# A change to a kernel

A Trainium2 kernel in Tile for eight cores. Each change is traced through the code before it is run; then its result is given, and at the end why.

## The inputs

From the reference program:

~~~python
kernel_name = 'mk_hybrid_d1_jaxref_r8_1b6fe1'
~~~

The reference program's inputs, by name, type and shape, before any split over the cores:

~~~text
L0_attn_a_hidden_states: bfloat16 [8, 256, 256]
L0_attn_a_q_a_w: bfloat16 [192, 256]
L0_attn_a_q_a_ln_w: bfloat16 [192]
L0_attn_a_q_a_ln_b: bfloat16 [192]
L0_attn_a_q_b_w: bfloat16 [2048, 192]
L0_attn_a_q_rope_w: bfloat16 [1024, 192]
L0_attn_a_kv_a_w: bfloat16 [128, 256]
L0_attn_a_kv_a_ln_w: bfloat16 [64]
L0_attn_a_kv_a_ln_b: bfloat16 [64]
L0_attn_a_kv_b_w: bfloat16 [4096, 64]
L0_attn_a_o_w: bfloat16 [256, 2048]
L0_attn_b_W_in: bfloat16 [1024, 256]
L0_attn_b_conv_w: bfloat16 [512, 512]
L0_attn_b_W_x: bfloat16 [160, 512]
L0_attn_b_W_dt: bfloat16 [512, 128]
L0_attn_b_b_dt: bfloat16 [512]
L0_attn_b_D: bfloat16 [512]
L0_attn_b_W_out: bfloat16 [256, 512]
L0_ffn_gate_cp: bfloat16 [2033]
L0_ffn_up_cp: bfloat16 [2033]
L0_ffn_down_cp: bfloat16 [2033]
~~~

## The kernel

This version passes the check below. Parts that the changes do not touch are left out, as marked.

~~~python
import math
import ml_dtypes
import numpy as np
import concourse.bass as bass
from concourse import mybir
from concourse.masks import make_identity
F32 = mybir.dt.float32
BF = mybir.dt.bfloat16
AF = mybir.ActivationFunctionType
ALU = mybir.AluOpType
NCORES = 8
NT = 8
NS = 5
N_CP = 2033
N_SAMPLES = 262144
EPS = 1e-5
SCALE = 1.0 / math.sqrt(192.0)
ALLAX = ("core_a", "core_b", "hbm")
def input_shard_spec():
    return {
        "L0_attn_a_hidden_states": (ALLAX, None, None),
        "L0_attn_a_q_b_w": (ALLAX, None),
        "L0_attn_a_q_rope_w": (ALLAX, None),
        "L0_attn_a_kv_b_w": (ALLAX, None),
        "L0_attn_a_o_w": (None, ALLAX),
        "L0_attn_b_W_in": (None, "hbm"),
        "L0_attn_b_conv_w": (("core_a", "core_b"), None),
        "L0_attn_b_D": (("core_a", "core_b"),),
        "L0_attn_b_W_out": (ALLAX, None),
    }
def _spline_table():
# ... lines 32 to 39 left out
    taps = np.stack([np.clip(i + k - 1, 0, N_CP - 1) - (254 * core + 2 * p - 3) for k in range(4)])
    low = np.clip(taps.min(0).reshape(NCORES, 128, 2, 128).min(-1), 0, NT - NS)
    beta = np.zeros((NCORES, 128, 2, NS, 128), np.float64)
    for k in range(4):
        tap = taps[k] - low[core, p, half]
        assert tap.min() >= 0 and tap.max() < NS
        np.add.at(beta, (core, p, half, tap, col), w[k])
    mask = (low[..., None] == np.arange(4)).astype(np.float64)
    bf = ml_dtypes.bfloat16
    return beta.reshape(NCORES * 128, 2 * NS * 128).astype(bf), mask.reshape(NCORES * 128, 8).astype(bf)
def _rope_tables():
    inv = 1.0 / 10000.0 ** (np.arange(0, 64, 2, dtype=np.float32) / 64)
    fr = np.outer(np.arange(256, dtype=np.float32), inv)
    emb = np.concatenate([fr, fr], -1)
    cos, sin = np.cos(emb), np.sin(emb)
    sgn = np.concatenate([-np.ones(32), np.ones(32)])
    ssin = sin * sgn
    cq = np.concatenate([cos.T, cos.T], 0)
    sq = np.concatenate([ssin.T, ssin.T], 0)
    ck = np.concatenate([cos[:128], cos[128:]], 1)
    sk = np.concatenate([ssin[:128], ssin[128:]], 1)
    bf = ml_dtypes.bfloat16
    return np.concatenate([cq, sq], 1).astype(bf), np.concatenate([ck, sk], 1).astype(bf)
class _Op:
    def __init__(self, eng, dur, fn, deps, bank, frees, prio):
        self.eng, self.dur, self.fn, self.deps, self.bank, self.frees, self.prio = eng, dur, fn, deps, bank, frees, prio
        self.end = self.val = self.held = None
class _Plan:
    def __init__(self, banks, fill):
        self.ops, self.free, self.banks, self.fill = [], {}, {k: 0.0 for k in banks}, fill
    def op(self, eng, dur, fn, *deps, bank=False, frees=None, prio=0, ahead=0.0):
        o = _Op(eng, dur, fn, deps, bank, frees, prio)
        o.ahead = ahead
        self.ops.append(o)
        return o
    def start(self, o):
        t = self.free.get(o.eng, 0.0)
        for d in o.deps:
            if isinstance(d, tuple):
                if d[0].end is None:
                    return None
                t = max(t, d[0].end + d[1])
            else:
                t = max(t, d)
        if o.bank:
            if not self.banks:
                return None
            t = max(t, min(self.banks.values()))
        return t
    def run(self):
        while self.ops:
            _, t, _, i = min((t - o.ahead, t, o.prio, i) for i, o in enumerate(self.ops) for t in (self.start(o),) if t is not None)
            o = self.ops.pop(i)
            gap = t - self.free.get("T", 0.0)
            if o.eng == "T" and self.fill and gap > 0.3:
                idle = [k for k, f in self.banks.items() if f <= self.free.get("T", 0.0)]
                if len(idle) > 1:
                    self.fill(idle[-1], int(gap * 3.4))
            if o.bank:
                o.held = min(self.banks, key=self.banks.get)
                del self.banks[o.held]
                o.val = o.fn(o.held)
            else:
                o.val = o.fn()
            o.end = t + o.dur
            self.free[o.eng] = o.end
            if o.frees is not None:
                self.banks[o.frees.held] = o.end + 0.15
def kernel(tc, ins, outs):
    nc = tc.nc
    I = {k.replace("L0_", ""): v for k, v in ins.items()}
    out = outs[0]
    V, S, G, T = nc.vector, nc.scalar, nc.gpsimd, nc.tensor
    ENG = mybir.EngineType
    beta_np, shift_np = _spline_table()
    beta_d = nc.inline_tensor(beta_np, name="beta_tab")
    shift_d = nc.inline_tensor(shift_np, name="shift_tab")
    rq_np, rk_np = _rope_tables()
    ropeq_d = nc.inline_tensor(rq_np, name="ropeq_tab")
    ropek_d = nc.inline_tensor(rk_np, name="ropek_tab")
    zero_d = nc.inline_tensor(np.zeros((4, 15), ml_dtypes.bfloat16), name="zero_tab")
    cpd = nc.dram_tensor("cp_pad", [3 * 2048 + 15], BF)
    with tc.sbuf_pool(name="wp", bufs=1) as W, tc.sbuf_pool(name="wk", bufs=2) as K, \
            tc.psum_pool(name="ps", bufs=1) as PS, tc.manual_schedule():
        def st(shape, dt, name):
            return W.tile(shape, dt, name=name)
        def bank(i, dt=F32):
            return PS.tile([128, 512] if dt == F32 else [128, 1024], dt, name="b%d" % i, tag="b%d" % i, bufs=1)
# ... lines 128 to 130 left out
        qa = st([96, 8, 256], BF, "qa")
        vs = st([128, 256], BF, "vs")
        va = st([128, 8, 256], BF, "va")
        fs = st([128, 768], BF, "fs")
        fa = st([128, 8, 768], BF, "fa")
        bs = st([128, 384], BF, "bs")
        ba = st([128, 8, 384], BF, "ba")
        os_ = st([128, 2, 256], BF, "os")
# ... lines 139 to 148 left out
        qlb = st([96, 2], BF, "qlb")
        klw = st([128, 1], BF, "klw")
        klb = st([128, 1], BF, "klb")
        cw = st([128, 3, NT], BF, "cw")
        shift = st([128, 2, 4], BF, "shift")
# ... lines 154 to 173 left out
        make_identity(nc, ident[:])
        for m, nm in enumerate(("ffn_gate_cp", "ffn_up_cp", "ffn_down_cp")):
            G.dma_start(out=cpd[15 + 2048 * m:15 + 2048 * m + N_CP].rearrange("(o n) -> o n", o=1), in_=I[nm].rearrange("(o n) -> o n", o=1))
        G.dma_start(out=bass.AP(cpd, 0, [[2048, 4], [1, 15]]), in_=zero_d[:, :])
# ... lines 178 to 204 left out
        def rstd_pow(mv):
            ve = K.tile([128, 1], F32, name="ve")
            V.tensor_scalar(ve[:], mv[:, 1:2], EPS, None, op0=ALU.add)
            rs = K.tile([128, 1], F32, name="rs")
            G.tensor_tensor(rs[:], ve[:], mhalf[:], op=ALU.pow)
            return rs
        def rstd_sqrt(mv, n):
            sd = K.tile([128, n], F32, name="sd%d" % n)
            S.activation(sd[:], mv[:, :, 1], AF.Sqrt, bias=epst[:])
            rs = K.tile([128, n], F32, name="rq%d" % n)
            V.reciprocal(rs[:], sd[:])
            return rs
        def stats(src, dst):
            s6 = K.tile([128, 6], F32, name="s6")
            V.bn_stats(s6[:], src)
            V.bn_aggr(dst, s6[:])
        with tc.collective(replica_groups=[list(range(NCORES))],
                           shared_outs=[qa[:], va[:], fa[:], ba[:], oa[0][:], oa[1][:], ra[:]], sems=7) as cc:
            def bcast(i, dst, src):
                inc = cc.remote_dma_broadcast_einops(dst, src, remote_sem=cc.sems[i], repeat="R p f -> S p R f")
                cc.wait_inc(cc.sems[i], inc, acquire=[dst])
            def busy(n):
                pz = bank(3)
                for _ in range(n):
                    T.matmul(pz[:], lhsT=ident[:], rhs=x[:].rearrange("p b h -> p (b h)"), start=True, stop=True)
            pr = bank(4, BF)
            for c in range(2):
                for k in range(2):
                    T.transpose(pr[0:96, c * 256 + k * 128:c * 256 + k * 128 + 128], qrw[:, c * 96:c * 96 + 96], perm[:, k * 128:k * 128 + 128])
            S.activation(rs_[:].rearrange("p c f -> p (c f)"), pr[0:96, 0:512], AF.Copy)
            bcast(6, ra[:], rs_[:].rearrange("p c f -> p (c f)"))
            mvx = st([128, 2, 2], F32, "mvx")
# ... lines 237 to 242 left out
            for c in range(2):
                for h in range(2):
                    T.matmul(pa[0:96, c * 128 + h * 64:c * 128 + h * 64 + 64], lhsT=qbw[:, h, c * 96:c * 96 + 96],
                             rhs=kvbw[:, 2 * h, :], start=True, stop=True)
            S.activation(qs[:].rearrange("p c f -> p (c f)"), pa[0:96, 0:256], AF.Copy)
            bcast(0, qa[:], qs[:].rearrange("p c f -> p (c f)"))
            G.dma_start(out=klw[0:64, :], in_=I["attn_a_kv_a_ln_w"].rearrange("(p o) -> p o", o=1))
            G.dma_start(out=klb[0:64, :], in_=I["attn_a_kv_a_ln_b"].rearrange("(p o) -> p o", o=1))
            G.dma_start(out=dvec[:], in_=I["attn_b_D"].rearrange("(p o) -> p o", o=1))
            G.dma_start(out=wo[:], in_=I["attn_b_W_out"][:, :])
# ... lines 253 to 258 left out
            for hb in range(2):
                for c in range(2):
                    T.transpose(pw[:, hb * 320 + c * 96:hb * 320 + c * 96 + 96], qaw[:, c, hb * 128:hb * 128 + 128], ident[0:96, 0:96])
                T.transpose(pw[:, hb * 320 + 192:hb * 320 + 320], kvaw[:, hb * 128:hb * 128 + 128], ident[:])
            S.activation(wat[:].rearrange("p a b -> p (a b)"), pw[:, 0:640], AF.Copy)
            xt = st([128, 2, 256], BF, "xt")
            for b in range(2):
# ... lines 266 to 288 left out
            sq = K.tile([128, 2], F32, name="sdq")
# ... lines 290 to 292 left out
            sk_ = K.tile([128, 2], F32, name="sdk")
            S.activation(sk_[:], mvk[:, :, 1], AF.Sqrt, bias=epst[:])
            rq = K.tile([128, 2], F32, name="rqq")
            V.reciprocal(rq[:], sq[:])
            nmq = K.tile([128, 1], F32, name="nmq")
# ... lines 298 to 304 left out
            rk = K.tile([128, 2], F32, name="rqk")
            V.reciprocal(rk[:], sk_[:])
            nmk = K.tile([128, 2], F32, name="nmk")
            V.scalar_tensor_tensor(out=nmk[:], in0=mvk[:, :, 0], scalar=-1.0, in1=rk[:], op0=ALU.mult, op1=ALU.mult)
            for b in range(2):
                S.activation(kc[:, b, 128:192], plk[:, b * 128:b * 128 + 64], AF.Identity, scale=rk[:, b:b + 1], bias=nmk[:, b:b + 1])
            owt = st([128, 2, 256], BF, "owt")
            qt = st([96, 2, 256], BF, "qt")
            V.tensor_scalar(qt[:, 0, :], pq[0][0:96, 0:256], qlf[:, 0:1], qlf[:, 2:3], op0=ALU.mult, op1=ALU.add)
            S.activation(qt[:, 1, :], pq[1][0:96, 0:256], AF.Identity, scale=qlf[:, 1:2], bias=qlf[:, 3:4])
            S.activation(kc[:, :, 0:64], kc[:, :, 128:192], AF.Copy)
            S.activation(warm[:], ones[:], AF.Exp)
            busy(2)
# ... lines 318 to 320 left out
            k1 = K.tile([128, 2, 64], BF, name="k1")
            k2 = K.tile([128, 2, 64], BF, name="k2")
            V.tensor_tensor(k1[:], pkv[:, :, 64:128], ck, op=ALU.mult)
            V.tensor_tensor(k2[:, :, 0:32], pkv[:, :, 96:128], sk[:, :, 0:32], op=ALU.mult)
            V.tensor_tensor(k2[:, :, 32:64], pkv[:, :, 64:96], sk[:, :, 32:64], op=ALU.mult)
            V.tensor_tensor(kc[:, :, 64:128], k1[:], k2[:], op=ALU.add)
            def key_affine():
                for e in range(2):
                    h = slice(64 * e, 64 * e + 64)
                    for i, v in enumerate((klw, klb)):
                        V.tensor_copy(kle[h, 2 * e + i:2 * e + i + 1], v[0:64, :])
            dg = st([128, 2, NS, 3, 128], BF, "dg")
            cws = st([128, 2, 4, NS * 3], BF, "cws")
            cwh = st([128, 2, 2, NS * 3], BF, "cwh")
            cwb = st([128, 2, NS * 3], BF, "cwb")
            def windows():
                for hb in range(2):
                    for k in range(4):
                        G.tensor_tensor(cws[:, hb, k, :].rearrange("p (j m) -> p j m", m=3), cw[:, :, k:k + NS].rearrange("p m j -> p j m"),
                                        shift[:, hb, k:k + 1].unsqueeze(2).to_broadcast([128, NS, 3]), op=ALU.mult)
                G.tensor_tensor(cwh[:], cws[:, :, 0:2, :], cws[:, :, 2:4, :], op=ALU.add)
                G.tensor_tensor(cwb[:], cwh[:, :, 0, :], cwh[:, :, 1, :], op=ALU.add)
            def diagonals(hb):
                G.affine_select(out=dg[:, hb, :, :, :].rearrange("p j m r -> p (j m) r"),
                                in_=cwb[:, hb, :].unsqueeze(2).to_broadcast([128, NS * 3, 128]),
                                compare_op=ALU.is_equal, fill=0.0, base=0, pattern=[[0, NS * 3], [-1, 128]], channel_multiplier=1)
            windows()
            diagonals(0)
            kt = st([128, 2, 256], BF, "kt")
            def keys(plan):
                def tr(k):
                    pk = bank(k, BF)
                    for e in range(2):
                        for b in range(2):
                            T.transpose(pk[:, e * 256 + b * 128:e * 256 + b * 128 + 128], kc[:, b, e * 64:e * 64 + 128], ident[:])
                    return pk
                a = plan.op("V", 0.28, key_affine, 0.7, prio=-0.5)
                t = plan.op("T", 0.27, tr, 0.9, bank=True, prio=0)
                e0 = plan.op("V", 0.32, lambda: V.tensor_scalar(kt[:, 0, :], t.val[:, 0:256], kle[:, 0:1], kle[:, 1:2], op0=ALU.mult, op1=ALU.add),
                             (t, 0.2), (a, 0.1), prio=0)
                e1 = plan.op("S", 0.45, lambda: S.activation(kt[:, 1, :], t.val[:, 256:512], AF.Identity, scale=kle[:, 2:3], bias=kle[:, 3:4]),
                             (t, 0.2), (a, 0.1), (e0, -1.0), frees=t, prio=0)
                plan.op("V", 0.14, lambda: [V.tensor_copy(v[64:128, :], v[0:64, :]) for v in (klw, klb)], (a, 2.5), prio=3)
                return e0, e1
            def prep_v(plan):
                def tr(k):
                    pr2 = bank(k, BF)
                    for h in range(2):
                        for c in range(2):
                            T.transpose(pr2[:, h * 256 + c * 128:h * 256 + c * 128 + 128], ow[:, c, h * 128:h * 128 + 128], ident[:])
                    return pr2
                def mm(k):
                    pv = bank(k)
                    for h in range(2):
                        T.matmul(pv[h * 64:h * 64 + 64, 0:256], lhsT=kvbw[:, 2 * h + 1, :], rhs=owt[:, h, :], start=True, stop=True)
                    return pv
                t = plan.op("T", 0.27, tr, 1.5, bank=True, prio=3)
                e = plan.op("S", 0.48, lambda: S.activation(owt[:].rearrange("p a b -> p (a b)"), t.val[:, 0:512], AF.Copy), (t, 0.2), frees=t, prio=3)
                m = plan.op("T", 0.27, mm, (e, 0.17), bank=True, prio=3)
                e = plan.op("S", 0.27, lambda: S.activation(vs[:], m.val[:, 0:256], AF.Copy), (m, 0.2), frees=m, prio=3)
                return plan.op("G", 0.4, lambda: bcast(1, va[:], vs[:]), (e, 0.1), prio=3)
            cvd = st([128, 512], BF, "cvd")
            def cvd_mul():
                V.tensor_scalar(cvd[:], cvw[:], dvec[:, 0:1], None, op0=ALU.mult)
            cvt = st([128, 4, 128], BF, "cvt")
            def prep_b(plan):
                def tr(k_):
                    pc = bank(k_, BF)
                    for k in range(4):
                        T.transpose(pc[:, k * 128:k * 128 + 128], cvd[:, k * 128:k * 128 + 128], ident[:])
                    T.transpose(pc[:, 512:640], wiz[:], ident[:])
                    for k in range(4):
                        T.transpose(pc[:, 640 + k * 32:640 + k * 32 + 32], wo[:, k * 128:k * 128 + 128], ident[0:32, 0:32])
                    return pc
                def mm(k_):
                    pm = bank(k_)
                    for k in range(4):
                        T.matmul(pm[:, 0:128], lhsT=wix[:, k, :], rhs=cvt[:, k, :], start=(k == 0), stop=(k == 3))
                    return pm
                v = plan.op("V", 0.27, cvd_mul, 8.0, prio=20)
                t = plan.op("T", 0.67, tr, (v, 0.12), 13.0, bank=True, prio=20)
                c = plan.op("S", 0.48, lambda: S.activation(cvt[:].rearrange("p a b -> p (a b)"), t.val[:, 0:512], AF.Copy), (t, 0.2), prio=20)
                e = plan.op("S", 0.27, lambda: S.activation(bs[:, 128:384], t.val[:, 512:768], AF.Copy), (c, 0.0), frees=t, prio=20)
                m = plan.op("T", 0.27, mm, (c, 0.17), bank=True, prio=20)
                e = plan.op("S", 0.16, lambda: S.activation(bs[:, 0:128], m.val[:, 0:128], AF.Copy), (m, 0.2), (e, 0.0), frees=m, prio=20)
                plan.op("G", 0.4, lambda: bcast(3, ba[:], bs[:]), (e, 0.1), prio=20)
            def prep_f(plan):
                pf = [None, None]
                def mm(hb, js):
                    if js[0] == 0:
                        pf[hb] = bank((7, 1)[hb])
                    for j in js:
                        T.matmul(pf[hb][:, 0:384], lhsT=beta[:, hb, j, :], rhs=dg[:, hb, j, :, :].rearrange("p m r -> p (m r)"),
                                 start=(j == 0), stop=(j == NS - 1))
                def evac(hb):
                    S.activation(fs[:, hb * 384:hb * 384 + 256], pf[hb][:, 0:256], AF.Copy)
                    S.activation(fs[:, hb * 384 + 256:hb * 384 + 384].rearrange("p (q d) -> p q d", q=4),
                                 pf[hb][:, 256:384].rearrange("p (d q) -> p q d", q=4), AF.Copy)
                g = plan.op("G", 1.85, lambda: diagonals(1), prio=6)
                ends = []
                for hb in range(2):
                    m = plan.op("T", 0.4, lambda hb=hb: mm(hb, (0, 1)), (g, 0.1) if hb else 4.0, prio=10)
                    m = plan.op("T", 0.6, lambda hb=hb: mm(hb, (2, 3, 4)), (m, 0.0), prio=10)
                    ends.append(plan.op("S", 0.43, lambda hb=hb: evac(hb), (m, 0.2), prio=10))
                plan.op("G", 0.4, lambda: bcast(2, fa[:], fs[:]), *[(e, 0.1) for e in ends], prio=10)
                return ends
            qav = qa[:].rearrange("p r (c f) -> p r c f", c=2)
            rav = ra[:].rearrange("p r (c f) -> p r c f", c=2)
            qe = st([128, 8, 256], BF, "qe")
            qo = st([128, 8, 256], BF, "qo")
            ctxT = st([128, 8, 256], BF, "ctxT")
            rcs = st([128, 32], F32, "rcs")
            cosb = ropeq[:, 0:256].unsqueeze(1).to_broadcast([128, 2, 256])
            sinb = ropeq[:, 256:512].unsqueeze(1).to_broadcast([128, 2, 256])
            v2 = lambda t: t.rearrange("p (u s) -> p u s", u=2)
            def queries(plan, d):
                g2 = slice(2 * d, 2 * d + 2)
                pr = 2 * d - 1.5
                at = (0.0, 0.0, 2.0, 4.0)[d]
                def mm(b, k):
                    p_ = bank(b)
                    for u in range(2):
                        for c in range(2):
                            T.matmul(p_[:, u * 256:u * 256 + 256],
                                     lhsT=(qav[:, 2 * d + u, c, :], rav[:, 2 * d + u, c, 0:128], rav[:, 2 * d + u, c, 128:256])[k], rhs=qt[:, c, :],
                                     start=(c == 0), stop=(c == 1))
                    return p_
                def mult(k, src):
                    t_ = K.tile([128, 2, 256], BF, name="t%d" % k, bufs=4)
                    V.tensor_tensor(t_[:], v2(src[:]), (cosb, sinb)[k - 1], op=ALU.mult)
                    return t_
                def copy():
                    raw = K.tile([128, 512], BF, name="raw")
                    V.tensor_copy(raw[:], m1.val[:])
                    return raw
                def swap():
                    rot = K.tile([128, 512], BF, name="rot")
                    for k in range(4):
                        nc.sync.dma_start(out=rot[k * 32:k * 32 + 32, :], in_=c1.val[(k ^ 1) * 32:(k ^ 1) * 32 + 32, :])
                    return rot
                def add(e):
                    h = slice(64 * e, 64 * e + 64)
                    eng.tensor_tensor((qo, qe)[e][h, g2, :], t1.val[h], t2.val[h], op=ALU.add)
                m1 = plan.op("T", 0.5, lambda b: mm(b, 1), at, bank=True, prio=pr)
                if d < 2:
                    t1 = plan.op("V", 0.6, lambda: mult(1, m1.val), (m1, 0.18), frees=m1, prio=pr)
                    m2 = plan.op("T", 0.5, lambda b: mm(b, 2), (m1, 0.0), bank=True, prio=pr)
                    t2 = plan.op("V", 0.6, lambda: mult(2, m2.val), (m2, 0.18), frees=m2, prio=pr)
                else:
                    c1 = plan.op("V", 0.6, copy, (m1, 0.18), frees=m1, prio=pr)
                    s1 = plan.op("SP", 2.2, swap, (c1, 0.1), prio=pr)
                    t1 = plan.op("V", 0.34, lambda: mult(1, c1.val), (c1, 0.13), prio=pr)
                    t2 = plan.op("V", 0.34, lambda: mult(2, s1.val), (s1, 2.0), prio=pr)
                m0 = plan.op("T", 0.5, lambda b: mm(b, 0), at, (m1, 0.0), bank=True, prio=pr)
                a0 = plan.op("S", 0.48, lambda: S.activation(qe[0:64, g2, :], v2(m0.val[0:64, :]), AF.Copy), (m0, 0.2), prio=pr)
                a1 = plan.op("S", 0.48, lambda: S.activation(qo[64:128, g2, :], v2(m0.val[64:128, :]), AF.Copy), (a0, 0.0), frees=m0, prio=pr)
                eng, name, dur = (V, "V", 0.34) if d == 0 else (G, "G", 1.1)
                e1 = plan.op(name, dur, lambda: add(1), (t1, 0.1), (t2, 0.1), prio=pr)
                e0 = plan.op(name, dur, lambda: add(0), (e1, 0.0), prio=pr)
                return [[(a0, 0.17), (e1, 0.15)], [(a1, 0.17), (e0, 0.15)]]
            def pair(plan, p, qs_, ks):
                def scores(b, e):
                    ps_ = bank(b)
                    for kb in range(2):
                        T.matmul(ps_[:, kb * 256:kb * 256 + 256], lhsT=kt[:, e, kb * 128:kb * 128 + 128], rhs=(qe, qo)[e][:, p, :], start=True, stop=True)
                    return ps_
                def exp(s_):
                    pt_ = K.tile([128, 2, 256], BF, name="pt", bufs=16)
                    S.activation(pt_[:].rearrange("p a b -> p (a b)"), s_.val[:], AF.Exp, scale=SCALE)
                    return pt_
                def values(b):
                    pc_ = bank(b)
                    for e in range(2):
                        for qb in range(2):
                            o0 = (qb * 2 + e) * 65
                            for kb in range(2):
                                T.matmul(pc_[:, o0:o0 + 65], lhsT=es[e].val[:, kb, qb * 128:qb * 128 + 128], rhs=kc[:, kb, 128:193], start=(kb == 0), stop=(kb == 1))
                    return pc_[:, 0:260].rearrange("p (g f) -> p g f", f=65)
                rc = rcs[:, 4 * p:4 * p + 4].unsqueeze(2)
                def scale():
                    cx = K.tile([128, 4, 64], BF, name="cx", bufs=8)
                    V.tensor_tensor(cx[:], v.val[:, :, 0:64], rc.to_broadcast([128, 4, 64]), op=ALU.mult)
                    return cx
                def tr(b):
                    px_ = bank(b, BF)
                    cxf = c.val[:].rearrange("p g f -> p (g f)")
                    for qb in range(2):
                        T.transpose(px_[:, qb * 128:qb * 128 + 128], cxf[:, qb * 128:qb * 128 + 128], ident[:])
                    return px_
                es = []
                for e in range(2):
                    s_ = plan.op("T", 0.265, lambda b, e=e: scores(b, e), *qs_[e], (ks[e], 0.17), bank=True, prio=p)
                    es.append(plan.op("S", 0.48, lambda s_=s_: exp(s_), (s_, 0.2), frees=s_, prio=p))
                v = plan.op("T", 0.28, values, (es[0], 0.17), (es[1], 0.17), bank=True, prio=p)
                r = plan.op("V", 0.09, lambda: V.reciprocal(rc, v.val[:, :, 64:65]), (v, 0.2), prio=p, ahead=0.1)
                c = plan.op("V", 0.34, scale, (r, 0.127), frees=v, prio=p, ahead=0.1)
                t = plan.op("T", 0.14, tr, (c, 0.12), bank=True, prio=p)
                x_ = plan.op("V", 0.32, lambda: V.tensor_scalar(ctxT[:, p, :], t.val[:, 0:256], klw[:, 0:1], klb[:, 0:1], op0=ALU.mult, op1=ALU.add),
                             (t, 0.2), frees=t, prio=p)
                return r, es[1], x_
            def ctx_t(p, cx):
                px_ = bank(6, BF)
                cxf = cx[:].rearrange("p g f -> p (g f)")
                for qb in range(2):
                    T.transpose(px_[:, qb * 128:qb * 128 + 128], cxf[:, qb * 128:qb * 128 + 128], ident[:])
                dst = ctxT[:, p, :] if isinstance(p, int) else ctxT[:, p, :].rearrange("p o q -> p (o q)")
                V.tensor_scalar(dst, px_[:, 0:256], klw[:, 0:1], klb[:, 0:1], op0=ALU.mult, op1=ALU.add)
            res = []
            def res_start():
                res[:] = res or [bank(7), bank(1)]
                for b in range(2):
                    T.matmul(res[b][:, 0:256], lhsT=ident[:], rhs=x[:, b, :], start=True, stop=True)
            def o_mm(p):
                for b in range(2):
                    T.matmul(res[b][:, 0:256], lhsT=ctxT[:, p, b * 128:b * 128 + 128], rhs=va[:, p, :], start=False, stop=True, skip_group_check=True)
            def attention():
                plan = _Plan((3, 5, 6, 0, 2, 4), None)
                plan.free.update(V=0.7, S=1.8, G=4.0)
                ks = keys(plan)
                qs_ = [queries(plan, d) for d in range(4)]
                pairs = [pair(plan, p, qs_[p // 2], ks) for p in range(8)]
                v = prep_v(plan)
                banks = prep_f(plan)
                prep_b(plan)
                plan.op("S", 1.4, lambda: S.activation(warm[:], ones[:], AF.Silu), *[(pr[1], 0.0) for pr in pairs], prio=9)
                b = plan.op("V", 0.45, bounds, *[(pr[0], 0.13) for pr in pairs], prio=9)
                t = plan.op("T", 0.05, total, (b, 0.12), bank=True, prio=9)
                plan.op("V", 0.3, lambda: flagged(t.val), (t, 0.2), frees=t, prio=9)
                o = plan.op("T", 0.28, res_start, *[(e, 0.17) for e in banks], prio=15)
                for p in range(8):
                    o = plan.op("T", 0.27, lambda p=p: o_mm(p), (o, 0.0), (pairs[p][2], 0.12), (v, 4.5), prio=15)
                plan.run()
            def attention_max():
                res_start()
                with tc.For_i(0, 8) as p:
                    pcx = bank(5)
                    for e in range(2):
                        for qb in range(2):
                            ps_ = bank(3)
                            T.matmul(ps_[:, 0:256], lhsT=(qe, qo)[e][:, bass.ds(p, 1), qb * 128:qb * 128 + 128].rearrange("p o q -> p (o q)"), rhs=kt[:, e, :], start=True, stop=True)
                            mx = K.tile([128, 1], F32, name="mx")
                            V.reduce_max(mx[:], ps_[:, 0:256], axis=mybir.AxisListType.X)
                            nm = K.tile([128, 1], F32, name="nm")
                            V.tensor_scalar(nm[:], mx[:], -SCALE, None, op0=ALU.mult)
                            pe = K.tile([128, 256], BF, name="pe")
                            S.activation(pe[:], ps_[:, 0:256], AF.Exp, scale=SCALE, bias=nm[:])
# ... lines 567 to 569 left out
                            pet = K.tile([128, 256], BF, name="pet")
# ... lines 571 to 575 left out
                    rc = K.tile([128, 4], F32, name="rcm")
                    V.reciprocal(rc[:].unsqueeze(2), pcv[:, :, 64:65])
                    cx = K.tile([128, 4, 64], BF, name="cx", bufs=8)
# ... lines 579 to 587 left out
            xns = [st([128, 256], BF, "xns%d" % b) for b in range(2)]
            def fill(k, n):
                pz = bank(k)
                for _ in range(n):
                    T.matmul(pz[:], lhsT=ident[:], rhs=x[:].rearrange("p b h -> p (b h)"), start=True, stop=True)
            def moments(b):
                s6 = K.tile([128, 6], F32, name="s6b", bufs=4)
                mv = K.tile([128, 1, 2], F32, name="mvb", bufs=4)
                ve = K.tile([128, 1], F32, name="veb", bufs=4)
                rs = K.tile([128, 1], F32, name="rsb", bufs=4)
                return mv, rs, (lambda: V.bn_stats(s6[:], res[b][:, 0:256]),
                                lambda: V.bn_aggr(mv[:, 0, :], s6[:]),
                                lambda: V.tensor_scalar(ve[:], mv[:, 0, 1:2], EPS, None, op0=ALU.add),
                                lambda: G.tensor_tensor(rs[:], ve[:], mhalf[:], op=ALU.pow))
            def scaled(plan, b, mv, rs, ready, prio):
                return plan.op("V", 0.46, lambda: V.tensor_scalar(xns[b][:], res[b][:, 0:256], mv[:, 0, 0:1], rs[:, 0:1], op0=ALU.subtract, op1=ALU.mult),
                               ready, prio=prio, ahead=0.25)
            def norm(plan, b, ready, prio, begun=None):
                mv, rs, fs_ = begun or moments(b)
                p = (plan.op("V", 0.33, fs_[0], ready, prio=prio), 0.127) if begun is None else ready
                p = plan.op("V", 0.08, fs_[1], p, prio=prio, ahead=0.25)
                p = plan.op("V", 0.07, fs_[2], (p, 0.127), prio=prio, ahead=0.25)
                p = plan.op("G", 0.51, fs_[3], (p, 0.155), prio=prio, ahead=0.25)
                return scaled(plan, b, mv, rs, (p, 0.07), prio)
            def turn(plan, b, ready, prio):
                def tr(k):
                    pt = bank(k, BF)
                    for hb in range(2):
                        T.transpose(pt[:, hb * 128:hb * 128 + 128], xns[b][:, hb * 128:hb * 128 + 128], ident[:])
                    return pt
                t = plan.op("T", 0.14, tr, ready, bank=True, prio=prio)
                return plan.op("S", 0.27, lambda: S.activation(hts[b][:], t.val[:, 0:256].rearrange("p (a s) -> p a s", a=2), AF.Copy), (t, 0.19),
                               frees=t, prio=prio)
            def gated(plan, b, nblk, gate_l, up_l, down_r, ready, prio):
                ht, it_ = hts[b], its[b]
                def proj(k, wl, j):
                    p_ = bank(k)
                    for u in range(2):
                        for hb in range(2):
                            T.matmul(p_[:, u * 128:u * 128 + 128], lhsT=wl(j + u, hb), rhs=ht[:, hb, :], start=(hb == 0), stop=(hb == 1))
                    return p_
                def silu(g):
                    sg = K.tile([128, 256], BF, name="sg", bufs=8)
                    S.activation(sg[:], g.val[:, 0:256], AF.Silu)
                    return sg
                def mult(j, g, p, u, n):
                    V.tensor_tensor(it_[:, j:j + 2, :].rearrange("p a b -> p (a b)")[:, u:u + n], p.val[:, u:u + n], g.val[:, u:u + n], op=ALU.mult)
                def down(js):
                    for j in js:
                        T.matmul(res[b][:, 0:256], lhsT=it_[:, j, :], rhs=down_r(j), start=False, stop=(j == nblk - 1), skip_group_check=True)
                def gate(j):
                    g = plan.op("T", 0.27, lambda k: proj(k, gate_l, j), (ready, 0.17), bank=True, prio=prio)
                    return plan.op("S", 0.27, lambda: silu(g), (g, 0.2), frees=g, prio=prio)
                gs = {0: gate(0)}
                for j in range(0, nblk, 2):
                    last = j + 2 == nblk
                    if not last:
                        gs[j + 2] = gate(j + 2)
                    p = plan.op("T", 0.27, lambda k, j=j: proj(k, up_l, j), (ready, 0.17), bank=True, prio=prio)
                    n = 128 if last else 256
                    for u in range(0, 256, n):
                        m = plan.op("V", 0.07 + n / 960, lambda j=j, g=gs[j], p=p, u=u, n=n: mult(j, g, p, u, n), (p, 0.17), (gs[j], 0.15),
                                    frees=p if u + n == 256 else None, prio=prio)
                        js = [j + u // 128] if last else [j, j + 1]
                        d = plan.op("T", 0.135 * len(js), lambda js=js: down(js), (m, 0.12), *([(d, 0.0)] if j + u else []), prio=prio - 0.5)
                return d
            def ffn(plan, b, ready, prio):
                return gated(plan, b, 8,
                             lambda j, hb: fav[:, j, hb, 0:128],
                             lambda j, hb: fav[:, j, hb, 128:256],
                             lambda j: fav[:, :, j % 2, 256 + (j // 2) * 32:256 + (j // 2) * 32 + 32], ready, prio)
            def mixer(plan, b, ready, prio):
                return gated(plan, b, 4,
                             lambda j, hb: bav[:, 2 * j + hb, 1, :],
                             lambda j, hb: bav[:, 2 * j + hb, 0, :],
                             lambda j: bav[:, :, 2, j * 32:j * 32 + 32], ready, prio)
            def final(plan, b, ready, prio):
                n = norm(plan, b, ready, prio)
                d = ffn(plan, b, turn(plan, b, (n, 0.12), prio), prio)
                def send():
                    V.tensor_copy(os_[:, b, :], res[b][:, 0:256])
                    bcast(4 + b, oa[b][:], os_[:, b, :])
                    nc.sync.dma_start(out=out[:, b * 128:b * 128 + 128, :].rearrange("r p h -> p r h"), in_=oa[b][:])
                plan.op("V", 0.33, send, (d, 0.17), prio=prio)
# ... lines 672 to 674 left out
            def bounds():
                V.tensor_reduce(m[:, 0:1], rcs[:], axis=mybir.AxisListType.X, op=ALU.max)
                V.tensor_reduce(m[:, 1:2], rcs[:], axis=mybir.AxisListType.X, op=ALU.min)
                V.tensor_scalar(m[:, 2:3], m[:, 0:1], 1e30, None, op0=ALU.is_gt)
                V.tensor_scalar(m[:, 3:4], m[:, 1:2], 1e-30, None, op0=ALU.is_lt)
            def total(k):
                pb = bank(k)
                T.matmul(pb[0:1, 0:2], lhsT=ones[:], rhs=m[:, 2:4], start=True, stop=True)
                return pb
            def flagged(pb):
                V.tensor_reduce(fsum[:], pb[0:1, 0:2], axis=mybir.AxisListType.X, op=ALU.add)
                V.tensor_copy(flag[:], fsum[:])
            attention()
# ... lines 688 to 693 left out
            with tc.If(redo > 0):
# ... lines 695 to 697 left out
                S.activation(warm[:], ones[:], AF.Silu)
            plan = _Plan((0, 3, 5, 6, 4, 2), fill)
            plan.free["T"] = 0.3
            for b in range(2):
                if b == 0:
                    n = scaled(plan, b, *first[b][:2], 1.6, b)
                else:
                    n = norm(plan, b, 1.25, b, first[b])
                f = ffn(plan, b, turn(plan, b, (n, 0.12), b), b)
# ... lines 707 to 711 left out
~~~

## The check

Each version is built for the chip and then run in the instruction-level simulator with its race detector on. The run must end, and the outputs must be finite and agree with the reference within bounds. A version can fail by a data race, a semaphore race, a deadlock, NaN or inf, wrong values, a read of memory that it has not written, or a refusal by the build. The simulator fills memory that was never written with NaN and refuses most reads of bytes that still belong to an earlier tile. Tile gives a tile its slot at its first write; tiles of one tag take their slots in the order in which the code first writes them, while other ready work may be reordered; a deadlock over slots is found when the kernel is built.

## Change 1, to the kernel above

~~~diff
--- before.py
+++ after.py
@@ -65,15 +65,16 @@
         self.eng, self.dur, self.fn, self.deps, self.bank, self.frees, self.prio = eng, dur, fn, deps, bank, frees, prio
         self.end = self.val = self.held = None
 class _Plan:
-    def __init__(self, banks, fill):
-        self.ops, self.free, self.banks, self.fill = [], {}, {k: 0.0 for k in banks}, fill
+    def __init__(self, banks, fill, weight=0.0):
+        self.ops, self.free, self.banks, self.fill, self.weight = [], {}, {k: 0.0 for k in banks}, fill, weight
     def op(self, eng, dur, fn, *deps, bank=False, frees=None, prio=0, ahead=0.0):
-        o = _Op(eng, dur, fn, deps, bank, frees, prio)
+        one = isinstance(eng, str)
+        o = _Op((eng,) if one else eng, (dur,) if one else dur, (fn,) if one else fn, deps, bank, frees, prio)
         o.ahead = ahead
         self.ops.append(o)
         return o
     def start(self, o):
-        t = self.free.get(o.eng, 0.0)
+        t = 0.0
         for d in o.deps:
             if isinstance(d, tuple):
                 if d[0].end is None:
@@ -85,24 +86,26 @@
             if not self.banks:
                 return None
             t = max(t, min(self.banks.values()))
-        return t
+        k = min(range(len(o.eng)), key=lambda i: max(t, self.free.get(o.eng[i], 0.0)) + o.dur[i])
+        return max(t, self.free.get(o.eng[k], 0.0)), k
     def run(self):
         while self.ops:
-            _, t, _, i = min((t - o.ahead, t, o.prio, i) for i, o in enumerate(self.ops) for t in (self.start(o),) if t is not None)
+            _, _, i, t, k = min((s[0] - o.ahead + self.weight * o.prio, o.prio, i, *s) for i, o in enumerate(self.ops) for s in (self.start(o),) if s)
             o = self.ops.pop(i)
+            eng, fn = o.eng[k], o.fn[k]
             gap = t - self.free.get("T", 0.0)
-            if o.eng == "T" and self.fill and gap > 0.3:
+            if eng == "T" and self.fill and gap > 0.3:
                 idle = [k for k, f in self.banks.items() if f <= self.free.get("T", 0.0)]
                 if len(idle) > 1:
                     self.fill(idle[-1], int(gap * 3.4))
             if o.bank:
                 o.held = min(self.banks, key=self.banks.get)
                 del self.banks[o.held]
-                o.val = o.fn(o.held)
+                o.val = fn(o.held)
             else:
-                o.val = o.fn()
-            o.end = t + o.dur
-            self.free[o.eng] = o.end
+                o.val = fn()
+            o.end = t + o.dur[k]
+            self.free[eng] = o.end
             if o.frees is not None:
                 self.banks[o.frees.held] = o.end + 0.15
 def kernel(tc, ins, outs):
@@ -347,6 +350,9 @@
             windows()
             diagonals(0)
             kt = st([128, 2, 256], BF, "kt")
+            def evac(plan, dst, src, n, *deps, **kw):
+                return plan.op(("S", "V"), (0.05 + n / 1200, 0.07 + n / 960), (lambda: S.activation(dst, src(), AF.Copy), lambda: V.tensor_copy(dst, src())),
+                               *deps, **kw)
             def keys(plan):
                 def tr(k):
                     pk = bank(k, BF)
@@ -360,8 +366,8 @@
                              (t, 0.2), (a, 0.1), prio=0)
                 e1 = plan.op("S", 0.45, lambda: S.activation(kt[:, 1, :], t.val[:, 256:512], AF.Identity, scale=kle[:, 2:3], bias=kle[:, 3:4]),
                              (t, 0.2), (a, 0.1), (e0, -1.0), frees=t, prio=0)
-                plan.op("V", 0.14, lambda: [V.tensor_copy(v[64:128, :], v[0:64, :]) for v in (klw, klb)], (a, 2.5), prio=3)
-                return e0, e1
+                w = plan.op("V", 0.14, lambda: [V.tensor_copy(v[64:128, :], v[0:64, :]) for v in (klw, klb)], (a, 2.5), prio=3)
+                return e0, e1, w
             def prep_v(plan):
                 def tr(k):
                     pr2 = bank(k, BF)
@@ -375,9 +381,9 @@
                         T.matmul(pv[h * 64:h * 64 + 64, 0:256], lhsT=kvbw[:, 2 * h + 1, :], rhs=owt[:, h, :], start=True, stop=True)
                     return pv
                 t = plan.op("T", 0.27, tr, 1.5, bank=True, prio=3)
-                e = plan.op("S", 0.48, lambda: S.activation(owt[:].rearrange("p a b -> p (a b)"), t.val[:, 0:512], AF.Copy), (t, 0.2), frees=t, prio=3)
+                e = evac(plan, owt[:].rearrange("p a b -> p (a b)"), lambda: t.val[:, 0:512], 512, (t, 0.2), frees=t, prio=3)
                 m = plan.op("T", 0.27, mm, (e, 0.17), bank=True, prio=3)
-                e = plan.op("S", 0.27, lambda: S.activation(vs[:], m.val[:, 0:256], AF.Copy), (m, 0.2), frees=m, prio=3)
+                e = evac(plan, vs[:], lambda: m.val[:, 0:256], 256, (m, 0.2), frees=m, prio=3)
                 return plan.op("G", 0.4, lambda: bcast(1, va[:], vs[:]), (e, 0.1), prio=3)
             cvd = st([128, 512], BF, "cvd")
             def cvd_mul():
@@ -399,10 +405,10 @@
                     return pm
                 v = plan.op("V", 0.27, cvd_mul, 8.0, prio=20)
                 t = plan.op("T", 0.67, tr, (v, 0.12), 13.0, bank=True, prio=20)
-                c = plan.op("S", 0.48, lambda: S.activation(cvt[:].rearrange("p a b -> p (a b)"), t.val[:, 0:512], AF.Copy), (t, 0.2), prio=20)
-                e = plan.op("S", 0.27, lambda: S.activation(bs[:, 128:384], t.val[:, 512:768], AF.Copy), (c, 0.0), frees=t, prio=20)
+                c = evac(plan, cvt[:].rearrange("p a b -> p (a b)"), lambda: t.val[:, 0:512], 512, (t, 0.2), prio=20)
+                e = evac(plan, bs[:, 128:384], lambda: t.val[:, 512:768], 256, (c, 0.0), frees=t, prio=20)
                 m = plan.op("T", 0.27, mm, (c, 0.17), bank=True, prio=20)
-                e = plan.op("S", 0.16, lambda: S.activation(bs[:, 0:128], m.val[:, 0:128], AF.Copy), (m, 0.2), (e, 0.0), frees=m, prio=20)
+                e = evac(plan, bs[:, 0:128], lambda: m.val[:, 0:128], 128, (m, 0.2), (e, 0.0), frees=m, prio=20)
                 plan.op("G", 0.4, lambda: bcast(3, ba[:], bs[:]), (e, 0.1), prio=20)
             def prep_f(plan):
                 pf = [None, None]
@@ -412,16 +418,14 @@
                     for j in js:
                         T.matmul(pf[hb][:, 0:384], lhsT=beta[:, hb, j, :], rhs=dg[:, hb, j, :, :].rearrange("p m r -> p (m r)"),
                                  start=(j == 0), stop=(j == NS - 1))
-                def evac(hb):
-                    S.activation(fs[:, hb * 384:hb * 384 + 256], pf[hb][:, 0:256], AF.Copy)
-                    S.activation(fs[:, hb * 384 + 256:hb * 384 + 384].rearrange("p (q d) -> p q d", q=4),
-                                 pf[hb][:, 256:384].rearrange("p (d q) -> p q d", q=4), AF.Copy)
                 g = plan.op("G", 1.85, lambda: diagonals(1), prio=6)
                 ends = []
                 for hb in range(2):
                     m = plan.op("T", 0.4, lambda hb=hb: mm(hb, (0, 1)), (g, 0.1) if hb else 4.0, prio=10)
                     m = plan.op("T", 0.6, lambda hb=hb: mm(hb, (2, 3, 4)), (m, 0.0), prio=10)
-                    ends.append(plan.op("S", 0.43, lambda hb=hb: evac(hb), (m, 0.2), prio=10))
+                    e = evac(plan, fs[:, hb * 384:hb * 384 + 256], lambda hb=hb: pf[hb][:, 0:256], 256, (m, 0.2), prio=10)
+                    ends += [e, evac(plan, fs[:, hb * 384 + 256:hb * 384 + 384].rearrange("p (q d) -> p q d", q=4),
+                                     lambda hb=hb: pf[hb][:, 256:384].rearrange("p (d q) -> p q d", q=4), 128, (e, 0.0), prio=10)]
                 plan.op("G", 0.4, lambda: bcast(2, fa[:], fs[:]), *[(e, 0.1) for e in ends], prio=10)
                 return ends
             qav = qa[:].rearrange("p r (c f) -> p r c f", c=2)
@@ -458,7 +462,7 @@
                     for k in range(4):
                         nc.sync.dma_start(out=rot[k * 32:k * 32 + 32, :], in_=c1.val[(k ^ 1) * 32:(k ^ 1) * 32 + 32, :])
                     return rot
-                def add(e):
+                def add(e, eng):
                     h = slice(64 * e, 64 * e + 64)
                     eng.tensor_tensor((qo, qe)[e][h, g2, :], t1.val[h], t2.val[h], op=ALU.add)
                 m1 = plan.op("T", 0.5, lambda b: mm(b, 1), at, bank=True, prio=pr)
@@ -472,11 +476,11 @@
                     t1 = plan.op("V", 0.34, lambda: mult(1, c1.val), (c1, 0.13), prio=pr)
                     t2 = plan.op("V", 0.34, lambda: mult(2, s1.val), (s1, 2.0), prio=pr)
                 m0 = plan.op("T", 0.5, lambda b: mm(b, 0), at, (m1, 0.0), bank=True, prio=pr)
-                a0 = plan.op("S", 0.48, lambda: S.activation(qe[0:64, g2, :], v2(m0.val[0:64, :]), AF.Copy), (m0, 0.2), prio=pr)
-                a1 = plan.op("S", 0.48, lambda: S.activation(qo[64:128, g2, :], v2(m0.val[64:128, :]), AF.Copy), (a0, 0.0), frees=m0, prio=pr)
-                eng, name, dur = (V, "V", 0.34) if d == 0 else (G, "G", 1.1)
-                e1 = plan.op(name, dur, lambda: add(1), (t1, 0.1), (t2, 0.1), prio=pr)
-                e0 = plan.op(name, dur, lambda: add(0), (e1, 0.0), prio=pr)
+                a0 = evac(plan, qe[0:64, g2, :], lambda: v2(m0.val[0:64, :]), 512, (m0, 0.2), prio=pr)
+                a1 = evac(plan, qo[64:128, g2, :], lambda: v2(m0.val[64:128, :]), 512, (a0, 0.0), frees=m0, prio=pr)
+                adds = lambda e: (lambda: add(e, V), lambda: add(e, G))
+                e1 = plan.op(("V", "G"), (0.34, 1.1), adds(1), (t1, 0.1), (t2, 0.1), prio=pr)
+                e0 = plan.op(("V", "G"), (0.34, 1.1), adds(0), (e1, 0.0), prio=pr)
                 return [[(a0, 0.17), (e1, 0.15)], [(a1, 0.17), (e0, 0.15)]]
             def pair(plan, p, qs_, ks):
                 def scores(b, e):
@@ -516,7 +520,7 @@
                 c = plan.op("V", 0.34, scale, (r, 0.127), frees=v, prio=p, ahead=0.1)
                 t = plan.op("T", 0.14, tr, (c, 0.12), bank=True, prio=p)
                 x_ = plan.op("V", 0.32, lambda: V.tensor_scalar(ctxT[:, p, :], t.val[:, 0:256], klw[:, 0:1], klb[:, 0:1], op0=ALU.mult, op1=ALU.add),
-                             (t, 0.2), frees=t, prio=p)
+                             (t, 0.2), (ks[2], 0.1), frees=t, prio=p)
                 return r, es[1], x_
             def ctx_t(p, cx):
                 px_ = bank(6, BF)
@@ -534,7 +538,7 @@
                 for b in range(2):
                     T.matmul(res[b][:, 0:256], lhsT=ctxT[:, p, b * 128:b * 128 + 128], rhs=va[:, p, :], start=False, stop=True, skip_group_check=True)
             def attention():
-                plan = _Plan((3, 5, 6, 0, 2, 4), None)
+                plan = _Plan((3, 5, 6, 0, 2, 4), None, 0.05)
                 plan.free.update(V=0.7, S=1.8, G=4.0)
                 ks = keys(plan)
                 qs_ = [queries(plan, d) for d in range(4)]
~~~

### Trace

1. The hunks in order.
 - `_Plan.__init__`/`op`: gain `weight`; `eng`, `dur`, `fn` become tuples.
 - `start`: returns `(time, k)`, with `k` the engine choice that ends first.
 - `run`: new sort key, calls `fn = o.fn[k]`.
 - New `evac(plan, dst, src, n, ...)`: a copy on S or V.
 - `keys`: also returns `w`, the copy into `klw[64:128]`, `klb[64:128]`.
 - `prep_v`, `prep_b`: evacuations to `owt`, `vs`, `cvt`, `bs` through `evac`.
 - `prep_f`: local `evac(hb)` goes; two ops per half into `fs`, from banks 7 and 1.
 - `queries`: `a0`, `a1` through `evac`; the adds may run on V or G.
 - `pair`: `x_` also depends on `ks[2]`.
 - `attention`: weight 0.05.

2. Does the planner still run as Python? The key is `(s[0] - o.ahead + self.weight * o.prio, o.prio, i, *s)`, five values, unpacked to `_, _, i, t, k`. Index `i` is unique, so `t` and `k` are never compared. `if s` sees a tuple of two, true even for `(0.0, 0)`. The comprehension `[k for k, f in ...]` has its own scope, so `k` survives to `o.dur[k]`. A string engine is wrapped to a 1-tuple, so `k = 0` for every old op. Closed.

3. Can `min()` meet no startable op? Six banks are in the pool. The holders and their freeing ops are: key transposes by `e1` (needs `a`, `e0`); `m1` by `t1` or `c1`; `m2` by `t2`; `m0` by `a1` after `a0`; scores by `exp`; values by `scale` after `r`; context transpose by `x_`; `total` by `flagged`. The new dependency of `x_` is `w`, which needs only `a` and no bank. The `prep_v` and `prep_b` holders are freed by evacs that wait on the same transpose, matmul or earlier evac. No freeing op itself takes a bank, so a full set always drains.

4. The weight reorders emission: prio 20 adds 1.0, prio -1.5 subtracts 0.075. Ordering follows program order, so any reader emitted before its producer would read unwritten bytes. Is every producer a listed dependency? An op starts only if `d[0].end` is set, which means already emitted. Taking the readers:
 - scores e=0 reads `qe`: rows 0:64 from `a0`, rows 64:128 from `add(1, ...)`, which selects `(qo, qe)[1]`; the list is `[a0, e1]`. e=1 reads `qo`: `a1` and `e0`. `kt[:, e]` comes from `ks[e]`, still entries 0 and 1.
 - values needs both exps, scale needs `r`, the transpose needs `c`.
 - `o_mm(p)` needs `pairs[p][2]`, the `va` broadcast and the previous `o`.
 - `x_` reads all 128 rows of `klw`, `klb`. Rows 64:128 come only from `w`, at 2.5 after `a`. Formerly time alone placed `w` first; under the weight it could have slipped. The line `(t, 0.2), (ks[2], 0.1), frees=t` makes it explicit.

5. `prep_f`: both local uses of `evac` now resolve to the outer function, since the local definition is gone. The lambdas bind `hb=hb`. For hb=0 the tile is bank 7, columns 0:256, then 256:384 viewed as 4 by 32; for hb=1 bank 1. The second op depends on the first, and `ends` holds four ops. `res_start` takes new tiles of `b7` and `b1` and waits for all four, so the reads precede the overwrite. Broadcast 2 waits for all four, so `fs` is complete. `mm(1, ...)` needs `g` for `dg[:, 1]`.

6. Late-bound closures: `lambda: t.val[:, 0:512]` in `prep_v` and `prep_b` captures a `t` never reassigned there. `m` is assigned once after it. `m0` in `queries` is local to each call, as are `t1`, `t2`. `adds(1)` binds `e` as a parameter. The names `e` that are rebound are not read inside these lambdas. In `prep_b` the broadcast waits on the last `e`, which depends on the previous `e`, so all 384 columns of `bs` are present.

7. Are the new operands legal? `V.tensor_copy` reads PSUM in bf16 (`owt`, `cvt`, part of `bs`) or fp32 (`vs`, `qe`, `qo`, `fs`) and writes SBUF bf16. The Trainium skill's PSUM page lets VectorE read PSUM at any dtype at an element-aligned address; each copy has one PSUM input. Partitions match: `qo[64:128]` from `m0.val[64:128, :]`, `[64, 2, 256]` on both sides. G never receives a PSUM operand: its choices are the adds, over SBUF tiles `t1`, `t2` into `qe` or `qo`. On V, `t1.val[h]` and `t2.val[h]` start at the same partition, so the two-input quadrant hazard does not arise.

8. Could two engines now collide in a bank? `a0` on S and `a1` on V read one bank, rows 0:64 and 64:128; the `prep_b` evacs read one bank over the same quadrants. The skill's PSUM page counts a read against a read in one bank and quadrant as a collision. The bank-level dependency tracking serialises accesses of two engines to a bank of one tile, and these are slices of one tile. It covers `fs` too, where each half is one tile. Disjoint SBUF writes, such as `qe` rows 0:64 by V and 64:128 by G, share no bytes.

9. Could rotation over slots deadlock? `t1` and `t2` have 4 slots for 4 calls, `raw` and `rot` 2 for d = 2 and 3, `pt` 16 for 16 exps, `cx` 8 for 8 pairs. None rotates inside `attention`. Each tile is created inside the op that writes it, so creation order is write order. PSUM tags have one slot, and a bank returns to the pool only after the freeing reader is emitted. Emission therefore always lists a slot's readers before its next writer, and in-order queues cannot form a cycle.

10. Second plan: `_Plan((0, 3, 5, 6, 4, 2), fill)` keeps weight 0.0. The key differs from the old one only by dropping `t` as a tie-breaker when `t - ahead` is exactly equal. `sg` with 8 slots sees at most such tie swaps; mult ops still follow their gates. The fill test uses `eng == "T"`, a string from the tuple. Lines 707 to 711 are left out; the printed helpers carry their own dependencies.

11. Broadcast order on G may change between `bcast(1)`, `bcast(2)` and `bcast(3)`. Every core builds the same program, and semaphores 1, 2 and 3 are separate, so each wait counts only its own broadcast. The destinations `va`, `fa`, `ba` are distinct and not reused.

12. Numerics: S copy and V copy both round fp32 to bf16 or move bf16; the add is the same on V and G. Table state: Silu warm-up still waits for the second `exp` of each pair, and Copy is a filler function in every set by the skill's ScalarE page.

13. No step found a fault. The riskiest new access is `x_` reading `klw[64:128]` under a weighted order, closed by `(ks[2], 0.1)`; next is a bank shared by S and V, closed by same-tile bank tracking. The forecast is a pass.

Verdict before the run: it passes the check (chance of passing: 88 in 100).

### Result

The version passed the check.

## Why change 1 passed

A near version read memory that it had not written, or went out of bounds:

~~~text
concourse.bass_interp.WorkerFailure: Worker process crashed during simulation: 1 (exit code 1), 2 (exit code 1), 3 (exit code 1), 4 (exit code 1), 5 (exit code 1), 6 (exit code 1), 7 (exit code 1), 8 (exit code 1)
Worker 1 raised RuntimeError: Attempt to read data for sbuf tensor klw_128 (id: 29) accessed memory that's partially uninitialized
(The other workers' errors are in this exception's `raised`, and on stderr.)
~~~

From that version to this one:

~~~diff
--- before.py
+++ after.py
@@ -367,6 +367,6 @@
                 e1 = plan.op("S", 0.45, lambda: S.activation(kt[:, 1, :], t.val[:, 256:512], AF.Identity, scale=kle[:, 2:3], bias=kle[:, 3:4]),
                              (t, 0.2), (a, 0.1), (e0, -1.0), frees=t, prio=0)
-                plan.op("V", 0.14, lambda: [V.tensor_copy(v[64:128, :], v[0:64, :]) for v in (klw, klb)], (a, 2.5), prio=3)
-                return e0, e1
+                w = plan.op("V", 0.14, lambda: [V.tensor_copy(v[64:128, :], v[0:64, :]) for v in (klw, klb)], (a, 2.5), prio=3)
+                return e0, e1, w
             def prep_v(plan):
                 def tr(k):
@@ -521,5 +521,5 @@
                 t = plan.op("T", 0.14, tr, (c, 0.12), bank=True, prio=p)
                 x_ = plan.op("V", 0.32, lambda: V.tensor_scalar(ctxT[:, p, :], t.val[:, 0:256], klw[:, 0:1], klb[:, 0:1], op0=ALU.mult, op1=ALU.add),
-                             (t, 0.2), frees=t, prio=p)
+                             (t, 0.2), (ks[2], 0.1), frees=t, prio=p)
                 return r, es[1], x_
             def ctx_t(p, cx):
~~~

The change lets the planner trade start time against priority: `run` now sorts by `s[0] - o.ahead + self.weight * o.prio`, and `attention` passes 0.05. Emission order is program order, and a reader emitted before its writer has nothing to wait for.

The fragile place is the copy `v[64:128, :] <- v[0:64, :]` for `klw` and `klb`, with `prio=3` and `(a, 2.5)`. The DMA fills only rows 0:64. `x_` scales all 128 partitions of `ctxT[:, p, :]` by `klw[:, 0:1]`. In the earlier kernel no dependency joined the two. The sort by estimated start time put the copy first.

The near version has the weight but not the edge, and stopped with `sbuf tensor klw_128 ... accessed memory that's partially uninitialized`: rows 0:64 written, rows 64:128 not. The copy's penalty is 0.15 and that of `x_` for pair 0 is 0; a wider choice of engines may also move the pair earlier. The message does not name the reader, but the two versions differ in one dependency only, that of `x_` on `w`, and `x_` is the only op printed in this plan that reads rows 64:128 of `klw`.

Here `return e0, e1, w` and `(ks[2], 0.1)` in `x_` make `start` return None until `w` is emitted. Tile then orders read after write. The deciding rule comes from the code and the message.

On a chip. No chip run of this version is shown, and a pass in the simulator leaves that open.

The trace in hindsight. The forecast was right, and step 4 decided it: it names `klw[64:128]`, says that time alone had placed `w` first, and quotes `(ks[2], 0.1)`. Step 3 had already shown that the new edge cannot starve the banks.

Recounting the slots (4 calls of `t1`, 16 exps for `pt`, 8 `cx`), the four entries of `ends` and the five-part key agrees with the code. 

Step 10 rests partly on left-out lines and says so. Step 8 relies on the builder's bank tracking between S and V; the clean run settles that doubt for the simulator. The result also settles the reordered broadcasts and the late-bound lambdas there.

To carry over. When a list scheduler's sort key changes, look for each reader whose producer was kept ahead only by an estimated time, and check that it now has an explicit dependency, including for the second half of a buffer filled in two parts.
